# A change to a kernel

A Trainium2 kernel in raw Bass. Each change is traced through the code before it is run; then its result is given, and at the end why.

## The inputs

The reference program's inputs, by name, type and shape:

~~~text
x: float32 [3125, 128]
src: int32 [50000]
dst: int32 [50000]
edge_type_65: int32 [50000]
L0_gnn_w1: float32 [128, 128]
L0_gnn_b1: float32 [128]
L0_gnn_w2: float32 [128, 128]
L0_gnn_b2: float32 [128]
L0_gnn_gamma: float32 [128]
L0_gnn_beta: float32 [128]
L1_gnn_W_rel: float32 [65, 128, 128]
L1_gnn_W_root: float32 [128, 128]
L1_gnn_bias: float32 [128]
L1_gnn_W_res: float32 [128, 128]
L1_gnn_b_res: float32 [128]
L1_gnn_gamma: float32 [128]
L1_gnn_beta: float32 [128]
~~~

## The kernel

This version passes the check below. Parts that the changes do not touch are left out, as marked.

~~~python
import concourse.bass as bass
from concourse import mybir
from contextlib import ExitStack
def gnn_gin_then_relational_kernel(
    nc: bass.Bass,
    x: bass.AP,
    src: bass.AP,
    dst: bass.AP,
    edge_type: bass.AP,
    w1: bass.AP,
    b1: bass.AP,
    w2: bass.AP,
# ... lines 13 to 23 left out
):
# ... lines 25 to 30 left out
    ds = bass.ds
    P = 128
    N, D = x.shape
    E = src.shape[0]
    R = w_rel.shape[0]
    EPS = 1e-5
    BLOCKS = -(-N // P)
    NPAD = BLOCKS * P
    TAIL = N - (BLOCKS - 1) * P
    CHUNKS = -(-E // P)
    GROUP = 4
    RING = 32
    HALF = RING // 2
    GROUPS = RING // GROUP
    ITERS = -(-(CHUNKS + BLOCKS - 1) // RING)
    SLOTS = ITERS * RING
    SCOLS = -(-SLOTS // P)
    SLAST = SLOTS - (SCOLS - 1) * P
    BUCKETS = BLOCKS + 1
    PAD_DST = BLOCKS * P
    ECOLS = CHUNKS
# ... lines 52 to 55 left out
    BANK = 512
    NBANKS = -(-NPAD // BANK)
    CW = [(c * BANK, min(BANK, N - c * BANK)) for c in range(NBANKS)]
    TPB = BANK // P
    RO = R * D
    YW = 416
    YPAIRS = RO // (2 * YW)
    BPAIRS = 4
# ... lines 64 to 69 left out
    table = nc.dram_tensor("table", (N, RO), f32, kind="Internal").ap()
    table_rows = table.rearrange("n (r o) -> (n r) o", o=D)
# ... lines 72 to 74 left out
    with ctx:
        def sb(name, shape, dt):
            return ctx.enter_context(nc.sbuf_tensor(name, shape, dt))
        def sem(name):
            return ctx.enter_context(nc.semaphore(name))
        iota_i = sb("iota_i", [P, P], i32)
        part_i = sb("part_i", [P, SCOLS], i32)
        iota_row = sb("iota_row", [P, P], f32)
        slot_no = sb("slot_no", [P, SCOLS], f32)
# ... lines 84 to 89 stand in the diff
        wroot_sb = sb("wroot_sb", [P, D], f32)
        wres_sb = sb("wres_sb", [P, D], f32)
        wrel_sb = sb("wrel_sb", [P, R, D], f32)
        vec = sb("vec", [P, 8], f32)
        V_B1, V_B2, V_G0, V_E0, V_BIAS, V_BRES, V_G1, V_E1 = range(8)
        bias_sum = sb("bias_sum", [P, 1], f32)
        eps_sb = sb("eps_sb", [P, 1], f32)
        counts = sb("counts", [P, BUCKETS + 1], f32)
        tot = sb("tot", [P, BUCKETS + 1], f32)
        zeros = sb("zeros", [P, BUCKETS], f32)
        ends = sb("ends", [P, BUCKETS], f32)
        starts = sb("starts", [P, BUCKETS], f32)
        ends_i = sb("ends_i", [P, BUCKETS], i32)
        starts_i = sb("starts_i", [P, BUCKETS], i32)
# ... lines 104 to 113 left out
        block_base = sb("block_base", [P, SCOLS], f32)
        block_col = sb("block_col", [P, SCOLS], f32)
# ... lines 116 to 118 left out
        type_rows = sb("type_rows", [P, SCOLS, P], bf16)
        src_t = sb("src_t", [P, SLOTS], i32)
        key_t = sb("key_t", [P, SLOTS], i32)
        dloc_t = sb("dloc_t", [P, SLOTS + GROUP], f32)
        type_t = sb("type_t", [P, SLOTS + GROUP], f32)
        xT = sb("xT", [P, NPAD], f32)
        x1T = sb("x1T", [P, NPAD], f32)
        rel_count = sb("rel_count", [R, NPAD], f32)
        idx_now = sb("idx_now", [P, RING], i32)
# ... lines 128 to 134 left out
        flat = stage[:, :, :].rearrange("p a b -> p (a b)")
        hT = flat[:, 0:NPAD]
        gT = flat[:, NPAD:2 * NPAD]
        sqT = flat[:, 2 * NPAD:3 * NPAD]
        x_in = flat[:, 3 * NPAD:4 * NPAD].rearrange("p (t f) -> p t f", f=P)
        y_out = x_in
        base = 4 * NPAD
        slot_rows = flat[:, base:base + SCOLS * 3 * P].bitcast(i32).rearrange("p (j k e) -> p j k e", j=SCOLS, k=3)
        base += SCOLS * 3 * P
        slot_vals = flat[:, base:base + 4 * SCOLS * P].rearrange("p (k j e) -> p k j e", k=4, j=SCOLS)
        K_SRC, K_DLOC, K_TYPE, K_KEY = range(4)
        def prep(n):
            a = 2 * NPAD + n * ECOLS
            return flat[:, a:a + ECOLS]
        edge_data = flat[:, 2 * NPAD:2 * NPAD + 3 * ECOLS].bitcast(i32).rearrange("p (k e) -> p k e", k=3)
        dst_i = edge_data[:, 1, :]
        dst_next = prep(3).bitcast(i32)
# ... lines 152 to 158 stand in the diff
        pos_i = flat[:, 3 * ECOLS:4 * ECOLS].bitcast(i32)
        hi_i = flat[:, 4 * ECOLS:5 * ECOLS].bitcast(i32)
        hi_f = flat[:, 5 * ECOLS:6 * ECOLS]
        addr_i = flat[:, 6 * ECOLS:9 * ECOLS].bitcast(i32).rearrange("p (k e) -> p k e", k=3)
        bucket_off = sb("bucket_off", [P, BUCKETS], f32)
        scat_idx = sb("scat_idx", [P, 3], i32)
# ... lines 165 to 170 stand in the diff
        bn_ms = sb("bn_ms", [P, 1], f32)
        bn_shift = sb("bn_shift", [P, 1], f32)
        ps = ctx.enter_context(nc.psum_tensor("ps", [P, 8 * BANK], f32))
        acc = ps[:, 0:NBANKS * BANK]
# ... lines 175 to 180 stand in the diff
        s_const = sem("s_const")
        s_dst0 = sem("s_dst0")
        s_dst = sem("s_dst")
        s_pad = sem("s_pad")
        s_edges = sem("s_edges")
        s_x = sem("s_x")
        s_w = sem("s_w")
        s_wrel = sem("s_wrel")
        s_cnt = sem("s_cnt")
        s_tot = sem("s_tot")
        s_flag = sem("s_flag")
        s_chunk = sem("s_chunk")
# ... lines 193 to 199 stand in the diff
        s_valt = sem("s_valt")
        s_tables = sem("s_tables")
        s_xtp = sem("s_xtp")
        s_xt = sem("s_xt")
# ... lines 204 to 208 left out
        s_idx = sem("s_idx")
        s_row = [sem(f"s_row{j}") for j in range(RING)]
        s_slot = sem("s_slot")
        s_onehot = sem("s_onehot")
        s_cmm = sem("s_cmm")
        s_cadd = sem("s_cadd")
# ... lines 215 to 217 left out
        s_m2 = sem("s_m2")
        s_h2 = sem("s_h2")
        s_var = sem("s_var")
        s_sd = sem("s_sd")
# ... lines 222 to 228 stand in the diff
        s_lsd = sem("s_lsd")
        s_ln = sem("s_ln")
        s_tile = sem("s_tile")
        s_ymm = sem("s_ymm")
        s_ya = sem("s_ya")
        s_yd = sem("s_yd")
        s_st = [[sem(f"s_st{a}{b}") for b in range(2)] for a in range(2)]
        s_tbc = [sem(f"s_tbc{h}") for h in range(2)]
        s_toh = sem("s_toh")
        s_oh = sem("s_oh")
        s_inv = sem("s_inv")
# ... lines 240 to 247 stand in the diff
        PE, DVE = mybir.EngineType.PE, mybir.EngineType.DVE
        def slot_columns(nc, engine, s0):
            return nc.values_load_multi_w_load_instructions(
                offs[0:1, ds(s0, GROUP)], engines=[engine], min_val=0, max_val=NPAD - P,
                skip_runtime_bounds_check_because="offs holds min(block, BLOCKS - 1) * P")[1]
        block = ctx.enter_context(nc.Block())
        @block.sync
        def _(sp):
            for a in range(2):
                for b in range(2):
                    sp.sem_inc(s_st[a][b], 16)
            sp.wait_ge(s_dst0, 1)
            sp.dma_start(dst_i[0:EP, :], dst[0:EFULL].rearrange("(p e) -> p e", e=ECOLS)).then_inc(s_dst, 16)
            sp.dma_start(dst_i[EP:EP + 1, 0:EREST], dst[EFULL:E].rearrange("(p e) -> p e", p=1)).then_inc(s_dst, 16)
            sp.dma_start(dst_next[0:EP, :], dst[1:EFULL + 1].rearrange("(p e) -> p e", e=ECOLS)).then_inc(s_dst, 16)
# ... lines 263 to 269 left out
            sp.wait_ge(s_pad, 2)
            sp.dma_start(edges3[CHUNKS - 1:CHUNKS, :, CREST:P], pad_edges[:, :, :]).then_inc(s_edges, 16)
            sp.dma_start(x_in[:, 0:BLOCKS - 1, :],
                         x[0:(BLOCKS - 1) * P, :].rearrange("(t p) f -> p t f", p=P)).then_inc(s_x, 16)
            sp.dma_start(x_in[0:TAIL, BLOCKS - 1, :], x[(BLOCKS - 1) * P:N, :]).then_inc(s_x, 16)
            sp.wait_ge(s_trows, SCOLS)
            sp.dma_start(slot_types[0:(SCOLS - 1) * P, :].rearrange("(j p) e -> p j e", p=P),
                         type_rows[:, 0:SCOLS - 1, :]).then_inc(s_tdram, 16)
            sp.dma_start(slot_types[(SCOLS - 1) * P:SLOTS, :],
                         type_rows[0:SLAST, SCOLS - 1, :]).then_inc(s_tdram, 16)
            def store_tile(t, row, tt, n):
                for hf in range(2):
                    sp.wait_ge(s_ya, t * HPAIR + (3 if hf == 0 else 5) + 2)
                    sp.nop(nofuse=True)
                    sp.wait_ge(s_yd, t * HPAIR + (2 if hf == 0 else 5) + 2)
# ... lines 285 to 287 left out
            with sp.Fori(0, YLOOPS) as it:
                for tt in range(2):
                    store_tile(it * 2 + tt, it * 2 * P + tt * P, tt, P)
            store_tile(BLOCKS - 1, (BLOCKS - 1) * P, 0, TAIL)
            types_flat = slot_types.rearrange("s e -> (s e)")
            def load_types(it, h):
                sp.dma_start(type_bc[:, h, :],
                             types_flat[ds(it * (RING * P) + h * (HALF * P), HALF * P)].partition_broadcast(R)
                             ).then_inc(s_tbc[h], 16)
            sp.wait_ge(s_tdram, 32)
            for h in range(2):
                load_types(0, h)
            with sp.Fori(1, ITERS) as it:
                for h in range(2):
                    sp.wait_ge(s_toh, it * GROUPS + (h + 1) * (GROUPS // 2) - GROUPS)
# ... lines 303 to 309 stand in the diff
                else:
                    sp.dma_start(out[n0:N, :], y_out[0:w, c * TPB, :]).then_inc(s_out, 16)
            sp.wait_ge(s_out, 16 * NBANKS)
            for a in range(2):
                for b in range(2):
                    stores = YLOOPS + (1 if a == 0 else 0)
                    sp.wait_ge(s_st[a][b], 16 + 16 * stores)
        @block.gpsimd
        def _(pool):
            nc.gpsimd.iota(iota_i[:, :], [[1, P]], base=0, channel_multiplier=0)
            nc.gpsimd.iota(part_i[:, :], [[P, SCOLS]], base=0, channel_multiplier=1).then_inc(s_iota, 1)
# ... lines 321 to 326 left out
            with pool.If(unordered > 0):
# ... lines 328 to 330 left out
                for k, arr in ((0, src), (2, edge_type)):
                    pool.dma_start(edge_data[0:EP, k, :],
                                   arr[0:EFULL].rearrange("(p e) -> p e", e=ECOLS)).then_inc(s_sdata, 16)
# ... lines 334 to 337 left out
                with pool.Fori(0, ECOLS) as q:
                    nc.gpsimd.tensor_copy(scat_idx[:, :], addr_i[:, :, ds(q, 1)].rearrange("p k e -> p (k e)"))
                    nc.gpsimd.tensor_copy(scat_val[:, :],
                                          edge_data[:, :, ds(q, 1)].rearrange("p k e -> p (k e)")).then_inc(s_scopy, 1)
# ... lines 342 to 347 left out
                    pool.wait_ge(s_scat, q * 48 + 48)
                    pool.nop(nofuse=True)
            pool.wait_ge(s_chunk, 1)
            for j in range(SCOLS):
# ... lines 352 to 379 stand in the diff
                act.dma_start(tile[:, :], wsrc[:, :]).then_inc(s_w, 16)
            act.dma_start(wrel_sb[:, :, :], w_rel.rearrange("r i o -> i r o")).then_inc(s_wrel, 16)
            for c in range(NBANKS):
# ... lines 383 to 390 stand in the diff
            for c, (n0, w) in enumerate(CW):
                act.wait_ge(s_m1, c + 1)
                nc.scalar.activation(gT[:, n0:n0 + w], bank(c, w), ACT.Relu,
                                     bias=vec[:, V_B1:V_B1 + 1]).then_inc(s_h1, 1)
            for c, (n0, w) in enumerate(CW):
# ... lines 396 to 416 stand in the diff
                for q in range(0, YPAIRS, 2):
                    act.wait_ge(s_ymm, t * YPAIRS + q + 1)
                    if q in (0, 6):
                        act.wait_ge(s_st[tt][q // HPAIR], it * 16 + 16)
                    nc.scalar.copy(stage[0:n, tt, q * 2 * YW:(q + 1) * 2 * YW].rearrange("p (b c) -> p b c", b=2),
                                   bank_pair((tt * YPAIRS + q) % BPAIRS)[0:n]).then_inc(s_ya, 1)
                    if q == 0 and more:
                        nc.scalar.copy(x1_tile[:, 1 - tt, :], x1T[:, ds((t + 1) * P, P)]).then_inc(s_tile, 1)
            with act.Fori(0, YLOOPS) as it:
# ... lines 426 to 444 stand in the diff
            def link(ins):
# ... lines 446 to 456 stand in the diff
            dve.wait_ge(s_iota, 1)
# ... lines 458 to 474 stand in the diff
            link(nc.vector.tensor_tensor_scan(ends[:, :], zeros[:, :], tot[:, 0:BUCKETS], 0.0, ALU.add, ALU.add))
            link(nc.vector.tensor_tensor(starts[:, :], ends[:, :], tot[:, 0:BUCKETS], ALU.subtract))
            link(nc.vector.tensor_tensor(bucket_off[:, :], starts[:, :], aux[:, P:P + BUCKETS], ALU.add))
            link(nc.vector.tensor_scalar(ends_i[:, :], ends[:, :], float(P - 1), None, ALU.add))
            link(nc.vector.tensor_copy(starts_i[:, :], starts[:, :]))
            link(nc.vector.tensor_scalar(ends_i[:, :], ends_i[:, :], P.bit_length() - 1, None, ALU.arith_shift_right))
            link(nc.vector.tensor_scalar(starts_i[:, :], starts_i[:, :], P.bit_length() - 1, None,
                                         ALU.arith_shift_right))
            link(nc.vector.tensor_tensor(span[:, :], ends_i[:, :], starts_i[:, :], ALU.subtract))
            link(nc.vector.memset(nslots[:, :], 0.0))
            link(nc.vector.scalar_tensor_tensor(nslots[:, 0:BLOCKS], tot[:, 0:BLOCKS], 0.0, span[:, 0:BLOCKS],
                                                ALU.is_gt, ALU.mult))
            link(nc.vector.tensor_tensor_scan(slot_end[:, :], zeros[:, :], nslots[:, :], 0.0, ALU.add, ALU.add))
            link(nc.vector.tensor_tensor(shift[:, :], nslots[:, :], slot_end[:, :], ALU.subtract))
            link(nc.vector.tensor_tensor(shift[:, :], shift[:, :], starts_i[:, :], ALU.add))
            for j in range(SCOLS):
                last = nc.vector.tensor_scalar(cmp[:, j, :], slot_end[:, :], slot_no[:, j:j + 1], 0.0,
                                               ALU.is_le, ALU.add, accum_out=slot_block[:, j:j + 1])
            link(last)
            for j in range(SCOLS):
                last = nc.vector.scalar_tensor_tensor(pick[:, j, :], iota_row[:, 0:BUCKETS], slot_block[:, j:j + 1],
                                                      shift[:, :], ALU.is_equal, ALU.mult,
                                                      accum_out=slot_shift[:, j:j + 1])
# ... lines 498 to 502 left out
            nc.vector.tensor_scalar(block_col[:, :], slot_block[:, :], float(BLOCKS - 1), float(P),
                                    ALU.min, ALU.mult).then_inc(s_bcol, 1)
            unordered = dve.value_load(flag[0:1, 0:1], min_val=0, max_val=E)
            with dve.If(unordered > 0):
                nc.vector.memset(zrow, 0.0)
                nc.vector.memset(pos, 0.0).then_inc(s_dsort, 1)
                with dve.Fori(0, BUCKETS) as b:
                    dve.wait_ge(s_dsort, b * 4 + 1)
                    nc.vector.tensor_scalar(mask, block_f, iota_row[:, ds(b, 1)], None,
                                            ALU.is_equal).then_inc(s_dsort, 1)
                    dve.wait_ge(s_dsort, b * 4 + 2)
                    nc.vector.tensor_tensor_scan(rank, zrow, mask, 0.0, ALU.add, ALU.add).then_inc(s_dsort, 1)
                    dve.wait_ge(s_dsort, b * 4 + 3)
                    nc.vector.scalar_tensor_tensor(rank, rank, bucket_off[:, ds(b, 1)], mask,
                                                   ALU.add, ALU.mult).then_inc(s_dsort, 1)
                    dve.wait_ge(s_dsort, b * 4 + 4)
                    nc.vector.tensor_tensor(pos, pos, rank, ALU.add).then_inc(s_dsort, 1)
                done = BUCKETS * 4 + 1
                dve.wait_ge(s_dsort, done)
                nc.vector.tensor_scalar(pos, pos, -1.0, None, ALU.add).then_inc(s_dsort, 1)
# ... lines 523 to 530 left out
                nc.vector.scalar_tensor_tensor(pos, hi_f, float(2 * P), pos, ALU.mult,
                                               ALU.add).then_inc(s_dsort, 1)
                dve.wait_ge(s_dsort, done + 5)
                for k in range(3):
                    last = nc.vector.tensor_scalar(addr_i[:, k, :], pos, float(k * P), None, ALU.add)
# ... lines 536 to 557 stand in the diff
                    onehot[:, par], iota_row[:, :].unsqueeze(1).to_broadcast([P, GROUP, P]),
                    dloc_t[:, ds(s0, GROUP)].unsqueeze(2).to_broadcast([P, GROUP, P]), ALU.is_equal)
            def slot_onehots(s0, par):
                node_onehot(s0, par)
                nc.vector.tensor_tensor(
                    onetype[:, par], iota_row[:, 0:R].unsqueeze(1).to_broadcast([P, GROUP, R]),
                    type_t[:, ds(s0, GROUP)].unsqueeze(2).to_broadcast([P, GROUP, R]),
                    ALU.is_equal).then_inc(s_onehot, 1)
            slot_onehots(0, 0)
            with dve.Fori(0, ITERS) as it:
                for g in range(GROUPS):
                    grp = it * GROUPS + g
                    s0 = it * RING + g * GROUP
                    cols = slot_columns(nc, DVE, s0)
                    dve.wait_ge(s_slot, grp * GROUP + RING)
                    slot_onehots(s0 + GROUP, 1 - g % 2)
                    dve.wait_ge(s_cmm, grp + 1)
                    for j in range(GROUP):
                        dve.wait_ge(s_cadd, grp * GROUP + j + 1)
# ... lines 577 to 613 stand in the diff
                        dve.wait_ge(s_st[tt][q // HPAIR], it * 16 + 16)
                    nc.vector.tensor_copy(
                        stage[0:n, tt, q * 2 * YW:(q + 1) * 2 * YW].rearrange("p (b c) -> p b c", b=2),
                        bank_pair((tt * YPAIRS + q) % BPAIRS)[0:n]).then_inc(s_yd, 1)
            dve.sem_inc(s_yd, 2)
            dve.sem_inc(s_ya, 2)
            with dve.Fori(0, YLOOPS) as it:
# ... lines 621 to 626 stand in the diff
                    par = g % 2
                    h, gh = divmod(g, GROUPS // 2)
                    if gh == 0:
                        dve.wait_ge(s_tbc[h], it * 16 + 16)
                    nc.vector.tensor_scalar(type_oh[:, par, :], type_bc[:, h, gh * GROUP * P:(gh + 1) * GROUP * P],
                                            slot_no[0:R, 0:1], None, ALU.is_equal).then_inc(s_toh, 1)
                    dve.wait_ge(s_slot, grp * GROUP + RING - GROUP + SLOTS)
                    node_onehot(it * RING + g * GROUP, par).then_inc(s_oh, 1)
                    dve.wait_ge(s_oh, grp + 1)
                    dve.wait_ge(s_wmm, grp + 1)
# ... lines 637 to 676 stand in the diff
                    par = g % 2
                    s0 = it * RING + g * GROUP
                    cols = slot_columns(nc, PE, s0)
                    pe.wait_ge(s_onehot, grp + 1)
                    pe.wait_ge(s_cadd, grp * GROUP + 1)
                    for j in range(GROUP):
                        last = nc.tensor.matmul(aux[0:R, j * P:(j + 1) * P], onetype[:, par, j, :],
                                                onehot[:, par, j, :], start=True, stop=True, skip_group_check=True)
                    last.then_inc(s_cmm, 1)
                    for j in range(GROUP):
                        pe.wait_ge(s_row[g * GROUP + j], it * 16 + 16)
                        nc.tensor.matmul(acc[:, ds(cols[j], P)], rows[:, g * GROUP + j, :], onehot[:, par, j, :],
                                         start=False, stop=False, skip_group_check=True).then_inc(s_slot, 1)
            pe.wait_ge(s_w, 16 * 12)
            for c, (n0, w) in enumerate(CW):
                pe.wait_ge(s_h, c + 1)
                nc.tensor.matmul(bank(c, w), w1_sb[:, :], hT[:, n0:n0 + w], start=True, stop=True).then_inc(s_m1, 1)
# ... lines 694 to 709 stand in the diff
                pe.wait_ge(s_tile, t + 1)
                for q in range(YPAIRS):
                    pe.wait_ge(s_ya if q % 2 == 0 else s_yd, t * HPAIR + q // 2 + 1)
                    dest = bank_pair((tt * YPAIRS + q) % BPAIRS)
                    for b in range(2):
                        col = (2 * q + b) * YW
                        last = nc.tensor.matmul(dest[0:n, b, :], x1_tile[:, tt, 0:n], wrel_flat[:, col:col + YW],
                                                start=True, stop=True)
                    last.then_inc(s_ymm, 1)
            with pe.Fori(0, YLOOPS) as it:
                for tt in range(2):
                    table_tile(it * 2 + tt, tt, P)
            table_tile(BLOCKS - 1, 0, TAIL)
            pe.wait_ge(s_ya, 2 + BLOCKS * HPAIR)
            pe.wait_ge(s_yd, 2 + BLOCKS * HPAIR)
# ... lines 725 to 730 left out
            def edge_weights(cols, par):
                for j in range(GROUP):
                    last = nc.tensor.matmul(aux[:, j * P:(j + 1) * P], type_oh[:, par, j * P:(j + 1) * P],
                                            rel_count[:, ds(cols[j], P)], start=True, stop=True,
                                            skip_group_check=True)
                last.then_inc(s_wmm, 1)
            pe.wait_ge(s_toh, 1)
            pe.wait_ge(s_wgt, 1)
            edge_weights(slot_columns(nc, PE, 0), 0)
            with pe.Fori(0, ITERS) as it:
                for g in range(GROUPS):
                    grp = it * GROUPS + g
                    par = g % 2
                    s0 = it * RING + g * GROUP
                    cols = slot_columns(nc, PE, s0)
                    pe.wait_ge(s_wgt, grp + 2)
                    pe.wait_ge(s_toh, grp + 2)
                    edge_weights(slot_columns(nc, PE, s0 + GROUP), 1 - par)
                    for j in range(GROUP):
# ... lines 750 to 762 stand in the diff
        'L1_gnn_gamma', 'L1_gnn_beta']
_OUTS = [((3125, 128), 'float32')]
def kernel(**inputs):
# ... lines 766 to 782 left out
~~~

## The check

Each version is built for the chip and then run in the instruction-level simulator with its race detector on. The run must end, and the outputs must be finite and agree with the reference within bounds. A version can fail by a data race, a semaphore race, a deadlock, NaN or inf, wrong values, a read of memory that it has not written, or a refusal by the build. The simulator fills memory that was never written with NaN and refuses most reads of bytes that still belong to an earlier tile.

## Change 1, to the kernel above

~~~diff
--- before.py
+++ after.py
@@ -84,6 +84,7 @@
         ident = sb("ident", [P, P], f32)
         before = sb("before", [P, P], f32)
         ones = sb("ones", [P, P], f32)
+        center = sb("center", [P, P], f32)
         avg = sb("avg", [P, P], f32)
         w1_sb = sb("w1_sb", [P, D], f32)
         w2_sb = sb("w2_sb", [P, D], f32)
@@ -152,7 +153,7 @@
         block_i = prep(4).bitcast(i32)
         block_f = prep(5)
         mask = prep(6)
-        lane = prep(7)
+        lanes = flat[:, 0:2 * NPAD].bitcast(bf16)[:, 0:BUCKETS * ECOLS].rearrange("p (b e) -> p b e", b=BUCKETS)
         rank = flat[:, 0:ECOLS]
         pos = flat[:, ECOLS:2 * ECOLS]
         zrow = flat[:, 2 * ECOLS:3 * ECOLS]
@@ -165,6 +166,12 @@
         scat_val = sb("scat_val", [P, 3], i32)
         bn6 = sb("bn6", [P, NBANKS, 6], f32)
         bn2 = sb("bn2", [P, 2], f32)
+        ln_sd = sb("ln_sd", [P, BLOCKS], f32)
+        ln_rs = sb("ln_rs", [P, BLOCKS], f32)
+        ln_nb = sb("ln_nb", [P, BLOCKS], f32)
+        ln6 = sb("ln6", [P, BLOCKS, 6], f32)
+        ln2 = sb("ln2", [P, BLOCKS, 2], f32)
+        shift_c = sb("shift_c", [P, 1], f32)
         bn_sd = sb("bn_sd", [P, 1], f32)
         bn_rs = sb("bn_rs", [P, 1], f32)
         bn_scale = sb("bn_scale", [P, 1], f32)
@@ -175,6 +182,11 @@
         aux = ps[:, 7 * BANK:8 * BANK]
         def bank(c, w=BANK):
             return ps[:, c * BANK:c * BANK + w]
+        def node_tiles(c):
+            return c * TPB, -(-CW[c][1] // P), min(P, CW[c][1])
+        def node_var(c):
+            t0, k, _ = node_tiles(c)
+            return aux[:, 8 + t0:8 + t0 + k]
         def bank_pair(n):
             return ps[:, 2 * BANK * n:2 * BANK * (n + 1)].rearrange("p (b c) -> p b c", b=2)[:, :, 0:YW]
         s_iota = sem("s_iota")
@@ -193,7 +205,7 @@
         s_bcol = sem("s_bcol")
         s_offp = sem("s_offp")
         s_off = sem("s_off")
-        s_srows = sem("s_srows")
+        s_srows = [sem(f"s_srows{j}") for j in range(SCOLS)]
         s_vals = sem("s_vals")
         s_trows = sem("s_trows")
         s_tdram = sem("s_tdram")
@@ -222,7 +234,14 @@
         s_scale = sem("s_scale")
         s_bn = sem("s_bn")
         s_u = sem("s_u")
-        s_mean = sem("s_mean")
+        s_eps = sem("s_eps")
+        s_ct = sem("s_ct")
+        s_ctc = sem("s_ctc")
+        s_cc = sem("s_cc")
+        s_lrs = sem("s_lrs")
+        s_lbc = sem("s_lbc")
+        s_lvar = sem("s_lvar")
+        s_o = sem("s_o")
         s_cent = sem("s_cent")
         s_sq = sem("s_sq")
         s_msq = sem("s_msq")
@@ -240,8 +259,6 @@
         s_wmm = sem("s_wmm")
         s_wgt = sem("s_wgt")
         s_zt = sem("s_zt")
-        s_oa = sem("s_oa")
-        s_od = sem("s_od")
         s_out = sem("s_out")
         s_dve = sem("s_dve")
         s_dsort = sem("s_dsort")
@@ -303,7 +320,7 @@
                     sp.nop(nofuse=True)
                     load_types(it, h)
             for c, (n0, w) in enumerate(CW):
-                sp.wait_ge(s_oa if c % 2 == 0 else s_od, c // 2 + 1)
+                sp.wait_ge(s_o, c + 1)
                 if w == BANK:
                     sp.dma_start(out[n0:n0 + w, :].rearrange("(t p) f -> p t f", p=P),
                                  y_out[:, c * TPB:(c + 1) * TPB, :]).then_inc(s_out, 16)
@@ -352,28 +369,26 @@
                 n = P if j < SCOLS - 1 else SLAST
                 pool.indirect_dma_start(slot_rows[0:n, j, :, :].rearrange("p k e -> p (k e)"), None, edges[:, :],
                                         bass.IndirectOffsetOnAxis(ap=slot_chunk_i[0:n, j:j + 1], axis=0)
-                                        ).then_inc(s_srows, 16)
-            def gather_layer(layer, source, index):
+                                        ).then_inc(s_srows[j], 16)
+            def gather_layer(layer, source):
                 with pool.Fori(0, ITERS) as it:
                     for h in range(2):
-                        pool.wait_ge(s_slot, it * RING + (h + 1) * HALF + layer * SLOTS)
-                        nc.gpsimd.tensor_copy(idx_now[:, h * HALF:(h + 1) * HALF],
-                                              index[:, ds(it * RING + h * HALF, HALF)]).then_inc(s_idx, 1)
                         pool.wait_ge(s_idx, it * 2 + h + 1 + layer * 2 * ITERS)
                         pool.nop(nofuse=True)
                         for j in range(h * HALF, (h + 1) * HALF):
                             pool.indirect_dma_start(rows[:, j, :], None, source,
                                                     bass.IndirectOffsetOnAxis(ap=idx_now[:, j:j + 1], axis=0)
                                                     ).then_inc(s_row[j], 16)
-            pool.wait_ge(s_tables, 4)
-            gather_layer(0, x[:, :], src_t)
+            gather_layer(0, x[:, :])
             for a in range(2):
                 for b in range(2):
                     stores = YLOOPS + (1 if a == 0 else 0)
                     pool.wait_ge(s_st[a][b], 16 + 16 * stores)
-            gather_layer(1, table_rows, key_t)
+            gather_layer(1, table_rows)
         @block.scalar
         def _(act):
+            act.wait_ge(s_eps, 1)
+            nc.scalar.activation(bn_sd[:, :], eps_sb[:, :], ACT.Sqrt).then_inc(s_sd, 1)
             for n, vsrc in enumerate((b1, b2, gamma0, beta0, bias, b_res, gamma1, beta1)):
                 act.dma_start(vec[:, n:n + 1], vsrc.rearrange("(p o) -> p o", o=1)).then_inc(s_w, 16)
             for tile, wsrc in ((w1_sb, w1), (w2_sb, w2), (wroot_sb, w_root), (wres_sb, w_res)):
@@ -383,8 +398,15 @@
                 w = min(BANK, NPAD - c * BANK)
                 act.wait_ge(s_xtp, c + 1)
                 nc.scalar.copy(xT[:, c * BANK:c * BANK + w], bank(c, w)).then_inc(s_xt, 1)
+            def put_indices(layer, index):
+                with act.Fori(0, ITERS) as it:
+                    for h in range(2):
+                        act.wait_ge(s_slot, it * RING + (h + 1) * HALF + layer * SLOTS)
+                        nc.scalar.copy(idx_now[:, h * HALF:(h + 1) * HALF],
+                                       index[:, ds(it * RING + h * HALF, HALF)]).then_inc(s_idx, 1)
+            act.wait_ge(s_tables, 1)
+            put_indices(0, src_t)
             act.wait_ge(s_w, 16 * 12)
-            act.wait_ge(s_const, 1)
             act.wait_ge(s_slot, RING + SLOTS)
             for c, (n0, w) in enumerate(CW):
                 nc.scalar.copy(hT[:, n0:n0 + w], bank(c, w)).then_inc(s_h, 1)
@@ -396,21 +418,27 @@
                 act.wait_ge(s_m2, c + 1)
                 nc.scalar.activation(hT[:, n0:n0 + w], bank(c, w), ACT.Relu,
                                      bias=vec[:, V_B2:V_B2 + 1]).then_inc(s_h2, 1)
-            def normalise(layer, func):
+            def batch_sd(layer):
                 act.wait_ge(s_var, layer + 1)
                 nc.scalar.activation(bn_sd[:, :], bn2[:, 1:2], ACT.Sqrt, bias=eps_sb[:, :]).then_inc(s_sd, 1)
-                act.wait_ge(s_scale, layer + 1)
-                for c, (n0, w) in enumerate(CW):
-                    nc.scalar.activation(hT[:, n0:n0 + w], hT[:, n0:n0 + w], func,
-                                         bias=bn_shift[:, :], scale=bn_scale[:, :]).then_inc(s_bn, 1)
-                for c, (n0, w) in enumerate(CW):
-                    act.wait_ge(s_cent, layer * NBANKS + c + 1)
-                    nc.scalar.activation(sqT[:, n0:n0 + w], hT[:, n0:n0 + w], ACT.Square).then_inc(s_sq, 1)
-                for c, (n0, w) in enumerate(CW):
-                    act.wait_ge(s_msq, layer * NBANKS + c + 1)
-                    nc.scalar.activation(sqT[:, n0:n0 + w], bank(c, w), ACT.Sqrt,
-                                         bias=eps_sb[:, :]).then_inc(s_lsd, 1)
-            normalise(0, ACT.Identity)
+            def node_sd(c, var):
+                t0, k, n = node_tiles(c)
+                nc.scalar.activation(ln_sd[0:n, t0:t0 + k], var[0:n], ACT.Sqrt,
+                                     bias=eps_sb[0:n, :]).then_inc(s_lsd, 1)
+            batch_sd(0)
+            act.wait_ge(s_ct, 1)
+            nc.scalar.copy(shift_c[:, :], aux[:, 0:1]).then_inc(s_ctc, 1)
+            act.wait_ge(s_ctc, 1)
+            for c, (n0, w) in enumerate(CW):
+                act.wait_ge(s_cent, c + 1)
+                nc.scalar.activation(sqT[:, n0:n0 + w], bank(c, w), ACT.Square, bias=shift_c[:, :]).then_inc(s_sq, 1)
+                nc.scalar.activation(hT[:, n0:n0 + w], bank(c, w), ACT.Identity,
+                                     bias=shift_c[:, :]).then_inc(s_cc, 1)
+                if c > 0:
+                    act.wait_ge(s_msq, c)
+                    node_sd(c - 1, node_var(c - 1))
+            act.wait_ge(s_msq, NBANKS)
+            node_sd(NBANKS - 1, node_var(NBANKS - 1))
             act.wait_ge(s_ln, NBANKS)
             nc.scalar.copy(x1_tile[:, 0, :], x1T[:, 0:P]).then_inc(s_tile, 1)
             def empty_tile(t, it, tt, n, more):
@@ -426,19 +454,27 @@
                 for tt in range(2):
                     empty_tile(it * 2 + tt, it, tt, P, True)
             empty_tile(BLOCKS - 1, YLOOPS, 0, TAIL, False)
+            act.wait_ge(s_tables, 4)
+            put_indices(1, key_t)
             act.wait_ge(s_slot, RING + 2 * SLOTS)
             for c, (n0, w) in enumerate(CW):
                 nc.scalar.activation(hT[:, n0:n0 + w], bank(c, w), ACT.Identity,
                                      bias=bias_sum[:, :]).then_inc(s_h2, 1)
-            normalise(1, ACT.Relu)
-            for c in range(0, NBANKS, 2):
-                act.wait_ge(s_zt, c + 1)
-                w = CW[c][1]
-                if w == BANK:
-                    nc.scalar.copy(y_out[:, c * TPB:(c + 1) * TPB, :],
-                                   bank(c).rearrange("p (t f) -> p t f", f=P)).then_inc(s_oa, 1)
-                else:
-                    nc.scalar.copy(y_out[0:w, c * TPB, :], bank(c)[0:w, 0:P]).then_inc(s_oa, 1)
+            batch_sd(1)
+            act.wait_ge(s_scale, 2)
+            for c, (n0, w) in enumerate(CW):
+                nc.scalar.activation(hT[:, n0:n0 + w], hT[:, n0:n0 + w], ACT.Relu,
+                                     bias=bn_shift[:, :], scale=bn_scale[:, :]).then_inc(s_bn, 1)
+            for c in range(NBANKS):
+                t0, k, n = node_tiles(c)
+                act.wait_ge(s_lvar, c + 1)
+                node_sd(c, ln2[:, t0:t0 + k, 1])
+                act.wait_ge(s_lrs, NBANKS + c + 1)
+                for t in range(k):
+                    last = nc.scalar.activation(y_out[0:n, t0 + t, :], bank(c)[0:n, t * P:(t + 1) * P], ACT.Identity,
+                                                bias=ln_nb[0:n, t0 + t:t0 + t + 1],
+                                                scale=ln_rs[0:n, t0 + t:t0 + t + 1])
+                last.then_inc(s_o, 1)
         @block.vector
         def _(dve):
             chain = [0]
@@ -446,11 +482,11 @@
                 chain[0] += 1
                 ins.then_inc(s_dve, 1)
                 dve.wait_ge(s_dve, chain[0])
+            nc.vector.memset(eps_sb[:, :], EPS).then_inc(s_eps, 1)
             nc.vector.memset(dst_i, PAD_DST)
             nc.vector.memset(dst_next, PAD_DST).then_inc(s_dst0, 1)
             nc.vector.memset(ones[:, :], 1.0)
             nc.vector.memset(avg[:, :], 1.0 / D)
-            nc.vector.memset(eps_sb[:, :], EPS)
             nc.vector.memset(zeros[:, :], 0.0)
             nc.vector.memset(x1T[:, N:NPAD], 0.0)
             nc.vector.memset(rel_count[:, :], 0.0).then_inc(s_cadd, 1)
@@ -458,17 +494,17 @@
             link(nc.vector.tensor_copy(iota_row[:, :], iota_i[:, :]))
             link(nc.vector.tensor_copy(slot_no[:, :], part_i[:, :]))
             nc.vector.tensor_scalar(before[:, :], iota_row[:, :], slot_no[:, 0:1], None, ALU.is_gt)
-            nc.vector.tensor_scalar(ident[:, :], iota_row[:, :], slot_no[:, 0:1], None,
-                                    ALU.is_equal).then_inc(s_const, 1)
+            link(nc.vector.tensor_scalar(ident[:, :], iota_row[:, :], slot_no[:, 0:1], None, ALU.is_equal))
+            nc.vector.tensor_scalar(center[:, :], ident[:, :], -1.0 / D, None, ALU.add).then_inc(s_const, 1)
             dve.wait_ge(s_dst, 64)
             link(nc.vector.tensor_scalar(block_i, dst_i, P.bit_length() - 1, None, ALU.arith_shift_right))
             link(nc.vector.tensor_copy(block_f, block_i))
             link(nc.vector.tensor_tensor(mask, dst_next, dst_i, ALU.is_lt))
             nc.vector.tensor_reduce(counts[:, BUCKETS:BUCKETS + 1], mask, AX.X, ALU.add)
             for b in range(BUCKETS):
-                link(nc.vector.tensor_scalar(lane, block_f, float(b), 0.0, ALU.is_equal, ALU.add,
-                                             accum_out=counts[:, b:b + 1]))
-            dve.sem_inc(s_cnt, 1)
+                last = nc.vector.tensor_scalar(lanes[:, b, :], block_f, float(b), 0.0, ALU.is_equal, ALU.add,
+                                               accum_out=counts[:, b:b + 1])
+            last.then_inc(s_cnt, 1)
             dve.wait_ge(s_tot, 1)
             link(nc.vector.tensor_copy(tot[:, :], aux[:, 0:BUCKETS + 1]))
             nc.vector.tensor_copy(flag[0:1, 0:1], tot[0:1, BUCKETS:BUCKETS + 1]).then_inc(s_flag, 1)
@@ -536,22 +572,36 @@
                 last.then_inc(s_pos, 1)
             dve.wait_ge(s_offp, 1)
             nc.vector.tensor_copy(offs[0:1, :], aux[0:1, :]).then_inc(s_off, 1)
-            dve.wait_ge(s_srows, 16 * SCOLS)
+            nc.vector.memset(dloc_t[:, SLOTS:], -1.0)
+            nc.vector.memset(type_t[:, SLOTS:], -1.0)
+            def slot_values(k):
+                for j in range(SCOLS):
+                    n = P if j < SCOLS - 1 else SLAST
+                    r, v = slot_rows[0:n, j], slot_vals[0:n, k, j]
+                    if k == K_SRC:
+                        dve.wait_ge(s_srows[j], 16)
+                        last = nc.vector.tensor_copy(v, r[:, 0])
+                    elif k == K_DLOC:
+                        last = nc.vector.tensor_scalar(v, r[:, 1], block_base[0:n, j:j + 1], None, ALU.subtract)
+                    elif k == K_TYPE:
+                        last = nc.vector.tensor_copy(v, r[:, 2])
+                    else:
+                        last = nc.vector.scalar_tensor_tensor(v, r[:, 0], float(R), r[:, 2], ALU.mult, ALU.add)
+                last.then_inc(s_vals, 1)
+            def slot_table(k, tab):
+                dve.wait_ge(s_valt, k + 1)
+                nc.vector.tensor_copy(tab[:, 0:SLOTS], aux[:, 0:SLOTS]).then_inc(s_tables, 1)
+            slot_values(K_SRC)
+            slot_values(K_DLOC)
+            slot_table(K_SRC, src_t)
+            slot_values(K_TYPE)
+            slot_table(K_DLOC, dloc_t)
+            slot_values(K_KEY)
+            slot_table(K_TYPE, type_t)
             for j in range(SCOLS):
                 n = P if j < SCOLS - 1 else SLAST
-                r = slot_rows[0:n, j]
-                v = slot_vals[0:n]
-                nc.vector.tensor_copy(v[:, K_SRC, j], r[:, 0])
-                nc.vector.tensor_scalar(v[:, K_DLOC, j], r[:, 1], block_base[0:n, j:j + 1], None, ALU.subtract)
-                nc.vector.tensor_copy(v[:, K_TYPE, j], r[:, 2])
-                nc.vector.scalar_tensor_tensor(v[:, K_KEY, j], r[:, 0], float(R), r[:, 2], ALU.mult,
-                                               ALU.add).then_inc(s_vals, 1)
-                nc.vector.tensor_copy(type_rows[0:n, j], r[:, 2]).then_inc(s_trows, 1)
-            nc.vector.memset(dloc_t[:, SLOTS:], -1.0)
-            nc.vector.memset(type_t[:, SLOTS:], -1.0)
-            for k, (tab) in enumerate((src_t, dloc_t, type_t, key_t)):
-                dve.wait_ge(s_valt, k + 1)
-                nc.vector.tensor_copy(tab[:, 0:SLOTS], bank(k, SLOTS)).then_inc(s_tables, 1)
+                nc.vector.tensor_copy(type_rows[0:n, j], slot_rows[0:n, j, 2]).then_inc(s_trows, 1)
+            slot_table(K_KEY, key_t)
             dve.wait_ge(s_tables, 4)
             def node_onehot(s0, par):
                 return nc.vector.tensor_tensor(
@@ -577,37 +627,38 @@
                         dest = rel_count[:, ds(cols[j], P)]
                         nc.vector.tensor_tensor(dest, dest, aux[0:R, j * P:(j + 1) * P],
                                                 ALU.add).then_inc(s_cadd, 1)
-            def normalise(layer, gam, bet, resid, dest):
+            dve.wait_ge(s_cadd, 1 + SLOTS)
+            nc.vector.tensor_scalar(rel_count[:, :], rel_count[:, :], 1.0, None, ALU.max).then_inc(s_inv, 1)
+            nc.vector.tensor_tensor(bias_sum[:, :], vec[:, V_BIAS:V_BIAS + 1], vec[:, V_BRES:V_BRES + 1], ALU.add)
+            def batch_norm(layer, gam, bet):
                 for c, (n0, w) in enumerate(CW):
                     dve.wait_ge(s_h2, layer * NBANKS + c + 1)
                     last = nc.vector.bn_stats(bn6[:, c, :], hT[:, n0:n0 + w])
                 link(last)
-                link(nc.vector.bn_aggr(bn2[:, :], bn6[:, :, :].rearrange("p c s -> p (c s)")))
-                dve.sem_inc(s_var, 1)
-                dve.wait_ge(s_sd, layer + 1)
+                nc.vector.bn_aggr(bn2[:, :], bn6[:, :, :].rearrange("p c s -> p (c s)")).then_inc(s_var, 1)
+                dve.wait_ge(s_sd, layer + 2)
                 link(nc.vector.reciprocal(bn_rs[:, :], bn_sd[:, :]))
                 link(nc.vector.tensor_tensor(bn_scale[:, :], bn_rs[:, :], vec[:, gam:gam + 1], ALU.mult))
                 link(nc.vector.tensor_tensor(bn_ms[:, :], bn2[:, 0:1], bn_scale[:, :], ALU.mult))
                 nc.vector.tensor_tensor(bn_shift[:, :], vec[:, bet:bet + 1], bn_ms[:, :],
                                         ALU.subtract).then_inc(s_scale, 1)
-                for c, (n0, w) in enumerate(CW):
-                    dve.wait_ge(s_bn, layer * NBANKS + c + 1)
-                    nc.vector.tensor_tensor(hT[:, n0:n0 + w], hT[:, n0:n0 + w], resid[:, n0:n0 + w],
-                                            ALU.add).then_inc(s_u, 1)
-                for c, (n0, w) in enumerate(CW):
-                    dve.wait_ge(s_mean, layer * NBANKS + c + 1)
-                    nc.vector.tensor_tensor(hT[:, n0:n0 + w], hT[:, n0:n0 + w], bank(c, w),
-                                            ALU.subtract).then_inc(s_cent, 1)
-                for c, (n0, w) in enumerate(CW):
-                    dve.wait_ge(s_lsd, layer * NBANKS + c + 1)
-                    link(nc.vector.reciprocal(sqT[:, n0:n0 + w], sqT[:, n0:n0 + w]))
-                    nc.vector.tensor_tensor(dest[:, n0:n0 + w], hT[:, n0:n0 + w], sqT[:, n0:n0 + w],
+            batch_norm(0, V_G0, V_E0)
+            for c, (n0, w) in enumerate(CW):
+                nc.vector.scalar_tensor_tensor(hT[:, n0:n0 + w], hT[:, n0:n0 + w], bn_scale[:, :], xT[:, n0:n0 + w],
+                                               ALU.mult, ALU.add).then_inc(s_u, 1)
+            for c in range(NBANKS + 1):
+                if c < NBANKS:
+                    t0, k, n = node_tiles(c)
+                    dve.wait_ge(s_lsd, c + 1)
+                    nc.vector.reciprocal(ln_rs[0:n, t0:t0 + k], ln_sd[0:n, t0:t0 + k]).then_inc(s_lrs, 1)
+                if c > 0:
+                    n0, w = CW[c - 1]
+                    dve.wait_ge(s_lbc, c)
+                    nc.vector.tensor_tensor(x1T[:, n0:n0 + w], hT[:, n0:n0 + w], bank(c - 1, w),
                                             ALU.mult).then_inc(s_ln, 1)
-            normalise(0, V_G0, V_E0, xT, x1T)
-            nc.vector.tensor_tensor(bias_sum[:, :], vec[:, V_BIAS:V_BIAS + 1], vec[:, V_BRES:V_BRES + 1], ALU.add)
-            link(nc.vector.tensor_scalar(rel_count[:, :], rel_count[:, :], 1.0, None, ALU.max))
-            nc.vector.reciprocal(rel_count[:, :], rel_count[:, :]).then_inc(s_wgt, 1)
             def empty_tile(t, it, tt, n):
+                part = rel_count[:, ds(t * P, P)]
+                nc.vector.reciprocal(part, part).then_inc(s_inv, 1)
                 for q in range(1, YPAIRS, 2):
                     dve.wait_ge(s_ymm, t * YPAIRS + q + 1)
                     if q in (1, 5):
@@ -621,6 +672,8 @@
                 for tt in range(2):
                     empty_tile(it * 2 + tt, it, tt, P)
             empty_tile(BLOCKS - 1, YLOOPS, 0, TAIL)
+            dve.wait_ge(s_inv, 1 + BLOCKS)
+            dve.sem_inc(s_wgt, 1)
             with dve.Fori(0, ITERS) as it:
                 for g in range(GROUPS):
                     grp = it * GROUPS + g
@@ -637,40 +690,62 @@
                     nc.vector.tensor_tensor(onehot[:, par], onehot[:, par],
                                             aux.rearrange("p (g n) -> p g n", g=GROUP), ALU.mult).then_inc(s_wgt, 1)
             dve.sem_inc(s_toh, 1)
-            normalise(1, V_G1, V_E1, x1T, gT)
-            for c in range(1, NBANKS, 2):
-                dve.wait_ge(s_zt, c + 1)
-                nc.vector.tensor_copy(y_out[:, c * TPB:(c + 1) * TPB, :],
-                                      bank(c).rearrange("p (t f) -> p t f", f=P)).then_inc(s_od, 1)
+            def norm_scale(c):
+                t0, k, n = node_tiles(c)
+                dve.wait_ge(s_lsd, NBANKS + c + 1)
+                link(nc.vector.reciprocal(ln_rs[0:n, t0:t0 + k], ln_sd[0:n, t0:t0 + k]))
+                nc.vector.scalar_tensor_tensor(ln_nb[0:n, t0:t0 + k], ln2[0:n, t0:t0 + k, 0], -1.0,
+                                               ln_rs[0:n, t0:t0 + k], ALU.mult, ALU.mult).then_inc(s_lrs, 1)
+            batch_norm(1, V_G1, V_E1)
+            for c in range(NBANKS + 1):
+                if c < NBANKS:
+                    n0, w = CW[c]
+                    dve.wait_ge(s_bn, c + 1)
+                    nc.vector.tensor_tensor(hT[:, n0:n0 + w], hT[:, n0:n0 + w], x1T[:, n0:n0 + w],
+                                            ALU.add).then_inc(s_u, 1)
+                if c > 0:
+                    t0, k, n = node_tiles(c - 1)
+                    dve.wait_ge(s_zt, c)
+                    for t in range(k):
+                        last = nc.vector.bn_stats(ln6[0:n, t0 + t, :], bank(c - 1)[0:n, t * P:(t + 1) * P])
+                    link(last)
+                    for t in range(k):
+                        last = nc.vector.bn_aggr(ln2[0:n, t0 + t, :], ln6[0:n, t0 + t, :])
+                    last.then_inc(s_lvar, 1)
+                if c > 1:
+                    norm_scale(c - 2)
+            norm_scale(NBANKS - 1)
         @block.tensor
         def _(pe):
             pe.wait_ge(s_const, 1)
-            pe.wait_ge(s_cnt, 1)
-            nc.tensor.matmul(aux[:, 0:BUCKETS + 1], ones[:, :], counts[:, :], start=True, stop=True)
-            nc.tensor.matmul(aux[:, P:P + BUCKETS], before[:, :], counts[:, 0:BUCKETS],
-                             start=True, stop=True).then_inc(s_tot, 1)
-            pe.wait_ge(s_bcol, 1)
-            for j in range(SCOLS):
-                last = nc.tensor.matmul(aux[0:1, j * P:(j + 1) * P], block_col[:, j:j + 1], ident[:, :],
-                                        start=True, stop=True)
-            last.then_inc(s_offp, 1)
-            pe.wait_ge(s_vals, SCOLS)
-            for k in range(4):
-                for j in range(SCOLS):
-                    n = P if j < SCOLS - 1 else SLAST
-                    last = nc.tensor.transpose(bank(k)[:, j * P:j * P + n], slot_vals[0:n, k, j, :], ident[0:n, 0:n])
-                last.then_inc(s_valt, 1)
             pe.wait_ge(s_x, 32)
-            pe.wait_ge(s_tables, 4)
             for t in range(BLOCKS):
                 n = P if t < BLOCKS - 1 else TAIL
                 last = nc.tensor.matmul(acc[:, t * P:(t + 1) * P], x_in[0:n, t, :], ident[0:n, :],
                                         start=(t % TPB == 0), stop=False, skip_group_check=True)
                 if t % TPB == TPB - 1 or t == BLOCKS - 1:
                     last.then_inc(s_xtp, 1)
+            pe.wait_ge(s_cnt, 1)
+            nc.tensor.matmul(aux[:, 0:BUCKETS + 1], ones[:, :], counts[:, :], start=True, stop=True)
+            nc.tensor.matmul(aux[:, P:P + BUCKETS], before[:, :], counts[:, 0:BUCKETS],
+                             start=True, stop=True).then_inc(s_tot, 1)
             pe.wait_ge(s_xt, NBANKS)
             pe.sem_inc(s_slot, RING)
+            pe.wait_ge(s_bcol, 1)
+            for j in range(SCOLS):
+                last = nc.tensor.matmul(aux[0:1, j * P:(j + 1) * P], block_col[:, j:j + 1], ident[:, :],
+                                        start=True, stop=True)
+            last.then_inc(s_offp, 1)
             pe.wait_ge(s_off, 1)
+            for k in range(4):
+                pe.wait_ge(s_vals, k + 1)
+                if k > 0:
+                    pe.wait_ge(s_tables, k)
+                for j in range(SCOLS):
+                    n = P if j < SCOLS - 1 else SLAST
+                    last = nc.tensor.transpose(aux[:, j * P:j * P + n], slot_vals[0:n, k, j, :], ident[0:n, 0:n])
+                last.then_inc(s_valt, 1)
+            pe.wait_ge(s_tables, 4)
             with pe.Fori(0, ITERS) as it:
                 for g in range(GROUPS):
                     grp = it * GROUPS + g
@@ -694,16 +769,30 @@
             for c, (n0, w) in enumerate(CW):
                 pe.wait_ge(s_h1, c + 1)
                 nc.tensor.matmul(bank(c, w), w2_sb[:, :], gT[:, n0:n0 + w], start=True, stop=True).then_inc(s_m2, 1)
-            def normalise(layer):
-                for c, (n0, w) in enumerate(CW):
-                    pe.wait_ge(s_u, layer * NBANKS + c + 1)
-                    nc.tensor.matmul(bank(c, w), avg[:, :], hT[:, n0:n0 + w],
-                                     start=True, stop=True).then_inc(s_mean, 1)
-                for c, (n0, w) in enumerate(CW):
-                    pe.wait_ge(s_sq, layer * NBANKS + c + 1)
-                    nc.tensor.matmul(bank(c, w), avg[:, :], sqT[:, n0:n0 + w],
-                                     start=True, stop=True).then_inc(s_msq, 1)
-            normalise(0)
+            pe.wait_ge(s_scale, 1)
+            nc.tensor.matmul(aux[:, 0:1], center[:, :], bn_shift[:, :], start=True, stop=True).then_inc(s_ct, 1)
+            for c, (n0, w) in enumerate(CW):
+                pe.wait_ge(s_u, c + 1)
+                nc.tensor.matmul(bank(c, w), center[:, :], hT[:, n0:n0 + w], start=True, stop=True).then_inc(s_cent, 1)
+            pe.wait_ge(s_ctc, 1)
+            for c in range(NBANKS + 1):
+                if c < NBANKS:
+                    t0, k, n = node_tiles(c)
+                    pe.wait_ge(s_sq, c + 1)
+                    for t in range(k):
+                        col = node_var(c)[0:n, t:t + 1]
+                        last = nc.tensor.matmul(col, sqT[:, (t0 + t) * P:(t0 + t) * P + n], avg[:, 0:1],
+                                                start=True, stop=True, skip_group_check=True)
+                    last.then_inc(s_msq, 1)
+                if c > 0:
+                    t0, k, n = node_tiles(c - 1)
+                    pe.wait_ge(s_cc, c)
+                    pe.wait_ge(s_lrs, c)
+                    for t in range(k):
+                        last = nc.tensor.matmul(bank(c - 1)[:, t * P:t * P + n],
+                                                ln_rs[0:n, t0 + t:t0 + t + 1].to_broadcast([n, P]), ident[0:n, 0:n],
+                                                start=True, stop=True, skip_group_check=True)
+                    last.then_inc(s_lbc, 1)
             wrel_flat = wrel_sb[:, :, :].rearrange("p r o -> p (r o)")
             pe.wait_ge(s_wrel, 16)
             def table_tile(t, tt, n):
@@ -750,13 +839,12 @@
                         pe.wait_ge(s_row[g * GROUP + j], it * 16 + 16 + 16 * ITERS)
                         nc.tensor.matmul(acc[:, ds(cols[j], P)], rows[:, g * GROUP + j, :], onehot[:, par, j, :],
                                          start=False, stop=False, skip_group_check=True).then_inc(s_slot, 1)
-            normalise(1)
-            for c, (n0, w) in enumerate(CW):
-                pe.wait_ge(s_ln, NBANKS + c + 1)
-                for t in range(-(-w // P)):
-                    n = min(P, w - t * P)
+            for c, (n0, w) in enumerate(CW):
+                pe.wait_ge(s_u, NBANKS + c + 1)
+                t0, k, n = node_tiles(c)
+                for t in range(k):
                     last = nc.tensor.transpose(bank(c)[0:n, t * P:(t + 1) * P],
-                                               gT[:, n0 + t * P:n0 + t * P + n], ident[:, :])
+                                               hT[:, n0 + t * P:n0 + t * P + n], ident[:, :])
                 last.then_inc(s_zt, 1)
 _INS = ['x', 'src', 'dst', 'edge_type_65', 'L0_gnn_w1', 'L0_gnn_b1', 'L0_gnn_w2', 'L0_gnn_b2', 'L0_gnn_gamma',
         'L0_gnn_beta', 'L1_gnn_W_rel', 'L1_gnn_W_root', 'L1_gnn_bias', 'L1_gnn_W_res', 'L1_gnn_b_res',
~~~

### Trace

1. Hunks, in order.
 - `center`, the `ln_*` tiles and `shift_c` are new SBUF tiles. `lane` becomes bf16 `lanes` over flat[0:2*NPAD]. `node_tiles` and `node_var` name columns of aux (bank 7).
 - Semaphores: `s_srows` becomes a list. s_eps, s_ct, s_ctc, s_cc, s_lrs, s_lbc, s_lvar and s_o are new. s_mean, s_oa and s_od go.
 - SP: output stores wait s_o. Pool: index copies leave, with the s_slot and s_tables waits.
 - ACT: a Sqrt warm-up, `put_indices`, and new norm code; `act.wait_ge(s_const, 1)` goes.
 - DVE: eps memset first, center, unlinked lane counts, slot tables in four stages through aux, `bias_sum` and the rel_count max moved up, new norms, per-tile reciprocals.
 - PE: x transposes first, tables through aux, centring matmuls, variance matmuls into aux columns, broadcast matmuls, final transposes.

2. Shapes. N=3125, so BLOCKS=25, NPAD=3200, TAIL=53, NBANKS=7 and BUCKETS=26. aux has 512 columns, and the old `bank(k, SLOTS)` already held SLOTS to one bank, so CHUNKS is at most 488. lanes needs 26*488=12688 bf16 at most and the view has 12800. It fits.

3. Do unlinked lane writes collide with the later `pos`, `zrow` and `rank`? Each b has its own row of lanes and its own counts column. `last.then_inc(s_cnt, 1)` leads to PE, then `dve.wait_ge(s_tot, 1)`, before any reuse. Closed by that wait.

4. Warm-up: `memset(eps_sb...).then_inc(s_eps, 1)`, then `act.wait_ge(s_eps, 1)`. s_sd becomes 1 at the warm-up, 2 and 3 at the layers; DVE waits `layer + 2`, that is 2 and 3. The count agrees. The removed s_const wait on ACT protected eps_sb, which s_eps now covers.

5. Does moving the x transposes first make a cycle? PE waits s_const, then s_x 32, before s_cnt. SP issues x after `s_pad` 2. The increments of s_pad are in lines left out; no printed line ties them to the counts. ident is linked before center raises s_const. No printed cycle.

6. Tables through aux. DVE order: values 0, values 1, table 0 (s_valt 1, s_tables 1), values 2, table 1, values 3, table 2, type_rows, table 3. PE k=0 needs s_vals 1; k=1 needs s_vals 2 and s_tables 1; k=3 needs s_vals 4 and s_tables 3. Each is met by a step that does not need it. The offs read of aux ends before `pe.wait_ge(s_off, 1)` lets k=0 write, and the gather loop follows `pe.wait_ge(s_tables, 4)`. No deadlock and no overlap.

7. Indices on ACT. it=0: h=0 waits s_slot 16, h=1 waits 32, both met by PE's `sem_inc(s_slot, RING)`. it=1, h=0 waits 48, so sixteen gathers were consumed and their idx_now reads have ended. Pool waits s_idx 1, 2, 3 and so on, and in layer 1 adds 2*ITERS, matching two increments per trip. Layer 1 waits s_tables 4 before key_t. The copied int32 values would be exact even in fp32, being below 2^24: src indices are below 3125 and keys below N*R. Closed.

8. The moved DVE lines after the gather loop:
 `dve.wait_ge(s_cadd, 1 + SLOTS)`
 `tensor_scalar(rel_count..., ALU.max).then_inc(s_inv, 1)`
 `tensor_tensor(bias_sum[:, :], vec[:, V_BIAS:V_BIAS + 1], vec[:, V_BRES:V_BRES + 1], ALU.add)`
 Who writes vec, and what orders that before this read? ACT issues `act.dma_start(vec[:, n:n + 1], ...).then_inc(s_w, 16)`, eight of them among the 12 that make s_w 192. The printed waits on s_w are ACT's and PE's `wait_ge(s_w, 16 * 12)`, both after the layer-0 gathers. In the old code bias_sum came after `normalise(0, ...)`, whose s_h2 waits came from ACT work after its s_w wait.

9. Does DVE get the order some other way before that line? Its waits are s_iota, s_dst, s_tot, s_offp, s_srows, s_valt, s_tables, s_slot, s_cmm and s_cadd.
 - s_cadd is DVE's own.
 - s_cmm and s_slot come from PE inside its gather loop, ahead of `pe.wait_ge(s_w, 16 * 12)`.
 - The rows behind s_slot come from Pool after s_idx, and s_idx comes from ACT's put_indices, ahead of `act.wait_ge(s_w, 16 * 12)`.
 - s_xt from ACT shows only that the DMAs were issued. The Trainium skill's DMA page says completion is given only by the full semaphore count, not by issue order.
 So the DMA write of vec columns 4 and 5 and the DVE read have no order. The batch_norm reads of vec come later, after s_h2, and are safe. DVE lines 498 to 502 and 523 to 530 are left out; nothing printed puts an s_w wait there. In time the loads probably landed long before, but no chain of waits says so.

10. Layer-0 variance in aux. PE at c waits only `s_sq` c+1 and writes node_var(c) in bank 7. ACT at the same c does Square (raises s_sq), then Identity, then `act.wait_ge(s_msq, c)` and `node_sd(c - 1, node_var(c - 1))`, which reads bank 7. Example c=1: s_sq=2 frees PE to write aux columns 12 to 15 while ACT may read columns 8 to 11. Does any wait part them? PE's later `s_lrs` 1 wait, which does follow the ACT read, stands after the c=1 variance matmuls, so it does not. The columns differ, but the skill's PSUM page says any two engines on one bank and quadrant at once collide, disjoint columns included. This is a possible bank conflict, unordered on each trip c=1 to 6.

11. The rest of layer 0. `shift_c` is read from aux before s_ctc, and PE waits s_ctc before overwriting aux. The broadcast matmul into bank c-1 waits `s_cc` c, after ACT's Square and Identity reads of it. DVE's product waits s_lbc. hT is rewritten by ACT only after s_cent, when PE has read it. The shift enters as center applied to bn_shift, and the bias addition restores it. The values are right.

12. rel_count: s_inv is 1 from max plus 25 reciprocals, and `dve.wait_ge(s_inv, 1 + BLOCKS)` precedes `sem_inc(s_wgt, 1)`. PE's edge_weights waits s_wgt 1. Closed.

13. Layer 1: s_u reaches 7+c+1, the PE transposes go into bank c, and s_zt, s_lvar, s_lsd 7+c+1 and s_lrs 7+c+1 follow one another. DVE's norm_scale(c-2) comes after bn_aggr(c-1), so ACT's s_lvar c+1 is not held back by it. The last bank uses 53 partitions throughout. s_o c+1 frees each store. No cycle.

14. Weighing. The bias_sum read of vec is unordered with its DMA on every schedule and comes first in the program. The aux bank overlap comes later; it is of the same kind. Counts, deadlock and values close. The forecast is a data race, with the read of vec in the moved `bias_sum` line as its first place.

Verdict before the run: it fails with a data race (chance of passing: 10 in 100).

### Result

The version failed with a data race.

~~~text
RaceCondition: Single-core race (core 0)
READ(vec) without proper synchronization with prior op WRITE(vec) that updates s_w to 80, but this READ only waited on s_w >= 0. The prior op is SDMA packets on HWDGE queue of Activation (qActDynamicHW) engines 0,1,2,3,4,5,6,7,8,9,10,11,12,13,14,15 (#4 on engine 0).
Prior Instruction I-520 : ACT DMACopy out=[dt.float32@vec_set+4:[[8, 128], [1, 1]]] in=[dt.float32@in_L1_gnn_bias_dram_set:[[1, 128], [1, 1]]] queue=qActDynamicHW mode=Copy oob_is_err=True cce_op=AluOpType.bypass single_packet=False ant_dge_precooked=True  update:S[s_w]+=16
Current Instruction I-1530 : DVE TensorTensor out=[dt.float32@bias_sum_set:[[1, 128], [1, 1]]] in=[dt.float32@vec_set+4:[[8, 128], [1, 1]], dt.float32@vec_set+5:[[8, 128], [1, 1]]] op=AluOpType.add 
~~~

## Trying a fix

Steps 8 and 9 found this fault: I-1530 is the moved `bias_sum` add, which waited on `s_w >= 0`, while I-520 loads vec column 4, raising `s_w` to 80. DVE needs the full 192, covering column 5. Step 10's unordered accesses to aux also need an `s_lsd` wait.

~~~diff
--- before.py
+++ after.py
@@ -630,4 +630,5 @@
             dve.wait_ge(s_cadd, 1 + SLOTS)
             nc.vector.tensor_scalar(rel_count[:, :], rel_count[:, :], 1.0, None, ALU.max).then_inc(s_inv, 1)
+            dve.wait_ge(s_w, 16 * 12)
             nc.vector.tensor_tensor(bias_sum[:, :], vec[:, V_BIAS:V_BIAS + 1], vec[:, V_BRES:V_BRES + 1], ALU.add)
             def batch_norm(layer, gam, bet):
@@ -780,4 +781,6 @@
                     t0, k, n = node_tiles(c)
                     pe.wait_ge(s_sq, c + 1)
+                    if c > 0:
+                        pe.wait_ge(s_lsd, c)
                     for t in range(k):
                         col = node_var(c)[0:n, t:t + 1]
~~~

The count 192 includes all twelve loads, which ACT issues before its gather work, so DVE's new wait closes the vec race without a cycle. For c above 0, `s_lsd` c follows ACT's read of aux for bank c-1; that read needs only `s_msq` c, raised by the preceding variance matmuls, so no cycle appears there either. The remaining risk is another race hidden behind the first, perhaps involving left-out lines. A pass is likely. Chance of passing: 83 in 100.

The patched version passed the check.

The pass confirms that the `s_w` wait ends the reported race and that both waits build and finish. It cures the fault; the patched version was not run on a chip. The `s_lsd` hunk was not tested alone, so its need is unproven by the runs; it gives up the overlap of bank c's variance matmuls with ACT's `node_sd(c - 1, ...)`. The forecast's "that read needs only `s_msq` c" is false: ACT first passes `act.wait_ge(s_cent, c + 1)`, which earlier PE matmuls meet.

## Why change 1 failed

The deciding rule is the DMA page of the Trainium skill: data has landed only once the full semaphore count has arrived. Before the change the add followed `normalise(0, ...)`, whose `s_h2` waits rest on ACT work after ACT's own s_w wait; that protected it.

On a chip a late load would give a wrong `bias_sum`. The loads are issued before the gathers, so a late landing is unlikely but nothing excludes it (not run).

The trace in hindsight. The trace's forecast was right, and steps 8 and 9 decided it.

Step 1 is false in saying that `node_tiles` names columns of aux: it returns a first tile, a tile count and a partition count, and only `node_var` slices aux. Step 8 is false in "both after the layer-0 gathers": ACT's wait follows `put_indices(0, src_t)`, whose last s_slot wait is SLOTS, so with the initial RING of 32 the last 32 gathers may be outstanding. Step 9's list of DVE waits omits `s_dve` and `s_dsort`, both raised by DVE, and it puts all of s_slot inside PE's gather loop, though the first 32 come from `sem_inc(s_slot, RING)` before it; the conclusion stands.

Step 13 is false in saying that s_lvar c + 1 is not held back by `norm_scale(c - 2)`: DVE raises it one trip later, after that call. There is still no cycle: apart from the wait of its own `link`, `norm_scale(c - 2)` waits only for ACT's `node_sd(c - 2, ...)`, which needs s_lvar c - 1 and, for c above 2, through ACT's trip before, the s_lrs of `norm_scale(c - 3)`, both raised by DVE earlier.

Step 10's missing order in bank 7 shows in the printed waits, but no message reported it, so the runs do not settle whether the check looks for it. In the patched version PE's wait for `s_lsd` c orders its write after ACT's read.

To carry over. When a line that reads DMA-loaded data is moved earlier on an engine, trace from its new place whether any wait still leads to the DMA's full semaphore count, because the old order may have come through another engine's wait.
